# A change to a kernel

A Trainium2 kernel in Tile for eight cores. Each change is traced through the code before it is run; then its result is given, and at the end why.

## The reference

~~~python
import numpy as np
import jax
import jax.numpy as jnp
def _softmax(x, axis=-1):
    return jax.nn.softmax(x, axis=axis)
def _gelu(x):
    return jax.nn.gelu(x, approximate=True)
def _silu(x):
    return jax.nn.silu(x)
def _sigmoid(x):
    return jax.nn.sigmoid(x)
def _layernorm(x, axis=-1, eps=1e-05):
    m = jnp.mean(x, axis=axis, keepdims=True)
    v = jnp.var(x, axis=axis, keepdims=True)
    return (x - m) / jnp.sqrt(v + eps)
def _scatter_add(tgt, idx, src, axis=0):
    return tgt.at[idx].add(src)
def _segment_sum(src, seg, n):
    return jax.ops.segment_sum(src, seg, n)
kernel_name = 'mk_seq_postln_d1_jaxref_r8_97cdf3'
def setup_float32(seed: int=0):
    np.random.seed(seed)
    _w = jnp.asarray
    def _L0_attn_setup():
        import jax, jax.numpy as jnp
        import numpy as np
        D = 128
        B, L = (4, 1024)
        EPS = 1e-06
        key = jax.random.key(0)
        ks = jax.random.split(key, 5)
        scale = 0.02
        X = jax.random.normal(ks[0], (B, L, D), dtype=jnp.float32)
        Wq = jax.random.normal(ks[1], (D, D), dtype=jnp.float32) * scale
        Wk = jax.random.normal(ks[2], (D, D), dtype=jnp.float32) * scale
        Wv = jax.random.normal(ks[3], (D, D), dtype=jnp.float32) * scale
        Wc = jax.random.normal(ks[4], (D, D), dtype=jnp.float32) * scale
        return {'X': X, 'Wq': Wq, 'Wk': Wk, 'Wv': Wv, 'Wc': Wc}
    _L0_attn_in = _L0_attn_setup()
    def _L0_ffn_setup():
        import jax, jax.numpy as jnp
        import numpy as np
        B, S, D, F, E, TOP_K = (4, 256, 128, 512, 8, 2)
        LN_EPS = 1e-05
        key = jax.random.key(0)
        ks = jax.random.split(key, 4)
        sc = lambda fan_in: 1.0 / np.sqrt(fan_in)
        return {'x': jax.random.normal(ks[0], (B, S, D), jnp.float32), 'W1': jax.random.normal(ks[1], (E, D, F), jnp.float32) * sc(D), 'b1': jnp.zeros((E, F), jnp.float32), 'W2': jax.random.normal(ks[2], (E, F, D), jnp.float32) * sc(F), 'b2': jnp.zeros((E, D), jnp.float32), 'Wr': jax.random.normal(ks[3], (D, E), jnp.float32) * sc(D), 'br': jnp.zeros((E,), jnp.float32), 'gamma': jnp.ones((D,), jnp.float32), 'beta': jnp.zeros((D,), jnp.float32)}
    _L0_ffn_in = _L0_ffn_setup()
    _d = {'L0_attn_X': _L0_attn_in['X'], 'L0_attn_Wq': _L0_attn_in['Wq'], 'L0_attn_Wk': _L0_attn_in['Wk'], 'L0_attn_Wv': _L0_attn_in['Wv'], 'L0_attn_Wc': _L0_attn_in['Wc'], 'L0_ffn_W1': _L0_ffn_in['W1'], 'L0_ffn_b1': _L0_ffn_in['b1'], 'L0_ffn_W2': _L0_ffn_in['W2'], 'L0_ffn_b2': _L0_ffn_in['b2'], 'L0_ffn_Wr': _L0_ffn_in['Wr'], 'L0_ffn_br': _L0_ffn_in['br'], 'L0_ffn_gamma': _L0_ffn_in['gamma'], 'L0_ffn_beta': _L0_ffn_in['beta']}
    _x0 = _d['L0_attn_X']
    _d['L0_attn_X'] = jax.random.normal(jax.random.fold_in(jax.random.key(0), 1), (8, 256, 128), dtype=_x0.dtype)
    del _x0
    return _d
def reference_float32(L0_attn_X, L0_attn_Wq, L0_attn_Wk, L0_attn_Wv, L0_attn_Wc, L0_ffn_W1, L0_ffn_b1, L0_ffn_W2, L0_ffn_b2, L0_ffn_Wr, L0_ffn_br, L0_ffn_gamma, L0_ffn_beta):
    def _L0_attn_ref(X, Wq, Wk, Wv, Wc):
        import jax, jax.numpy as jnp
        import numpy as np
        D = 128
        B, L = (4, 1024)
        EPS = 1e-06
        V = jnp.einsum('bld,de->ble', X, Wv)
        K = jnp.exp(jnp.einsum('bld,de->ble', X, Wk))
        K_factor = jnp.cumsum(K, axis=1) + EPS
        S = jnp.cumsum(K * V, axis=1) / K_factor
        Q = jax.nn.sigmoid(jnp.einsum('bld,de->ble', X, Wq))
        O = S * Q
        return jnp.einsum('bld,de->ble', O, Wc)
    def _L0_ffn_ref(x, W1, b1, W2, b2, Wr, br, gamma, beta):
        import jax, jax.numpy as jnp
        import numpy as np
        B, S, D, F, E, TOP_K = (4, 256, 128, 512, 8, 2)
        LN_EPS = 1e-05
        b, s, d = x.shape
        e = Wr.shape[1]
        rw = jax.nn.softmax(x.mean(axis=1) @ Wr + br, axis=-1)
        x_flat = x.reshape(-1, d)
        rw_tok = jnp.repeat(rw, s, axis=0)
        tk_w, tk_i = jax.lax.top_k(rw_tok, TOP_K)
        tk_w = jax.nn.softmax(tk_w, axis=-1)
        h = jax.nn.gelu(jnp.einsum('nd,edf->enf', x_flat, W1) + b1[:, None, :], approximate=False)
        expert_out = jnp.einsum('enf,efd->end', h, W2) + b2[:, None, :]
        onehot = jax.nn.one_hot(tk_i, e, dtype=x.dtype)
        cw = jnp.einsum('nk,nke->ne', tk_w, onehot)
        out = jnp.einsum('ne,end->nd', cw, expert_out).reshape(b, s, d)
        y = out + x
        mu = y.mean(axis=-1, keepdims=True)
        var = y.var(axis=-1, keepdims=True)
        return (y - mu) / jnp.sqrt(var + LN_EPS) * gamma + beta
    x = L0_attn_X
    x = _layernorm(x + _L0_attn_ref(x, L0_attn_Wq, L0_attn_Wk, L0_attn_Wv, L0_attn_Wc), axis=-1)
    x = _layernorm(x + _L0_ffn_ref(x, L0_ffn_W1, L0_ffn_b1, L0_ffn_W2, L0_ffn_b2, L0_ffn_Wr, L0_ffn_br, L0_ffn_gamma, L0_ffn_beta), axis=-1)
    return x
_drawn_inputs = setup_float32
def setup_float32(seed=0):
    import zlib
    import numpy as np
    out = dict(_drawn_inputs(seed))
    spreads = {'L0_ffn_b1': (0.0, 0.341),
     'L0_ffn_b2': (0.0, 0.278),
     'L0_ffn_br': (0.0, 0.1),
     'L0_ffn_gamma': (1.0, 0.2),
     'L0_ffn_beta': (0.0, 0.1)}
    factors = {'L0_attn_Wq': 8.0, 'L0_attn_Wk': 8.0, 'L0_attn_Wv': 8.0, 'L0_attn_Wc': 8.0}
    for name, (base, spread) in spreads.items():
        noise = np.random.default_rng([zlib.crc32(name.encode()), seed]).standard_normal(out[name].shape)
        drawn = base * np.exp(spread * noise) if base else spread * noise
        out[name] = jnp.asarray(drawn.astype(out[name].dtype))
    for name, factor in factors.items():
        out[name] = (out[name] * factor).astype(out[name].dtype)
    return out
def setup_inputs():
    return {k: jnp.asarray(v).astype(jnp.bfloat16) for k, v in setup_float32(0).items()}
def reference(**inputs):
    out = reference_float32(**{k: v.astype(jnp.float32) for k, v in inputs.items()})
    return jax.tree.map(lambda v: v.astype(jnp.bfloat16), out)
~~~

## The kernel

This version passes the check below.

~~~python
from concourse import bass, mybir
from concourse.libnrt import (
    PhysicalAddress,
    get_dma_mask_from_physical,
    logical_to_physical_core_id,
)
AF = mybir.ActivationFunctionType
OP = mybir.AluOpType
F32 = mybir.dt.float32
BF = mybir.dt.bfloat16
U32 = mybir.dt.uint32
ET = mybir.EngineType
def input_shard_spec():
    return {"L0_attn_X": (("core_a", "core_b", "hbm"), None, None)}
def kernel(tc, ins, outs):
    nc = tc.nc
    out = outs[0]
    X = ins["L0_attn_X"]
    P = 128
    with (
        tc.sbuf_pool(name="sb", bufs=1) as sb,
        tc.psum_pool(name="ps", bufs=1) as ps,
    ):
        def T(shape, dt, name):
            return sb.tile(shape, dt, name=name, tag=name)
        def PT(shape, dt, name, tag):
            return ps.tile(shape, dt, name=name, tag=tag)
        every = T([P, 2, 4, 2, P], BF, "every")
        mine = T([P, 2, P], BF, "mine")
        ident = T([P, P], BF, "ident")
        cen = T([P, P], BF, "cen")
        ones = T([P, P], BF, "ones")
        ui = T([P, P], BF, "ui")
        us = T([P, P], BF, "us")
        epsln = T([P, 1], F32, "epsln")
        half = T([P, 1], F32, "half")
        x = T([P, 2, P], BF, "x")
        wk = T([P, P], BF, "wk")
        wv = T([P, P], BF, "wv")
        wq = T([P, P], BF, "wq")
        wc = T([P, P], BF, "wc")
        wr = T([P, 8], BF, "wr")
        brz = T([P, 8], BF, "brz")
        b1z = T([P, 256], BF, "b1z")
        b2z = T([P, P], BF, "b2z")
        bez = T([P, P], BF, "bez")
        gam = T([P, P], BF, "gam")
        w1 = T([P, 8 * 512], BF, "w1")
        w1v = w1[:].rearrange("d (e f) -> d e f", e=8)
        w2 = T([P, 8, 2, 256], BF, "w2")
        w2f = w2[:].rearrange("f e g c -> f (e g c)")
        manual = tc.manual_schedule()
        manual.__enter__()
        nc.sync.dma_start(out=x[:], in_=X[0].rearrange("(p j) d -> p j d", j=2))
        nc.sync.dma_start(out=wk[:], in_=ins["L0_attn_Wk"][:, :])
        nc.sync.dma_start(out=wq[:], in_=ins["L0_attn_Wq"][:, :])
        nc.sync.dma_start(out=wv[:], in_=ins["L0_attn_Wv"][:, :])
        nc.scalar.preload_act_table_set("natural_log_exp_and_others")
        for q in range(4):
            e2 = slice(2 * q, 2 * q + 2)
            nc.sync.dma_start(out=w1v[:, e2], in_=ins["L0_ffn_W1"][e2].rearrange("e d f -> d e f"))
        for q in range(4):
            e2 = slice(2 * q, 2 * q + 2)
            nc.sync.dma_start(out=w2[:, e2],
                              in_=ins["L0_ffn_W2"][e2].rearrange("e (g f b) d -> f e g (b d)", b=2, g=2))
        nc.vector.memset(ident[:], 0.0)
        nc.vector.memset(ones[:], 1.0)
        nc.vector.memset(epsln[:], 1e-5)
        nc.vector.memset(half[:], 0.5)
        for t in (brz, b1z, b2z, bez):
            nc.vector.memset(t[:], 0.0)
        nc.gpsimd.dma_start(out=wc[:], in_=ins["L0_attn_Wc"][:, :])
        nc.gpsimd.affine_select(out=ident[:], in_=ident[:], pattern=[[-1, P]],
                                compare_op=OP.not_equal, fill=1.0, base=0, channel_multiplier=1)
        nc.gpsimd.dma_start(out=wr[:], in_=ins["L0_ffn_Wr"][:, :])
        nc.gpsimd.affine_select(out=ui[:], in_=ones[:], pattern=[[1, P]],
                                compare_op=OP.is_ge, fill=0.0, base=0, channel_multiplier=-1)
        nc.gpsimd.affine_select(out=us[:], in_=ones[:], pattern=[[1, P]],
                                compare_op=OP.is_gt, fill=0.0, base=0, channel_multiplier=-1)
        nc.gpsimd.dma_start(out=b1z[0:16, :], in_=ins["L0_ffn_b1"].rearrange("e (g f) -> (e g) f", g=2))
        nc.gpsimd.dma_start(out=brz[0:1, :], in_=ins["L0_ffn_br"][:].unsqueeze(0))
        nc.gpsimd.dma_start(out=bez[0:1, :], in_=ins["L0_ffn_beta"][:].unsqueeze(0))
        nc.gpsimd.dma_start(out=gam[:], in_=ins["L0_ffn_gamma"][:].unsqueeze(0).to_broadcast([P, P]))
        nc.gpsimd.dma_start(out=b2z[0:8, :], in_=ins["L0_ffn_b2"][:, :])
        xtp = [PT([P, P], BF, f"xtp{j}", ("b0", "b3")[j]) for j in range(2)]
        xT = T([P, 2, P], BF, "xT")
        for j in range(2):
            nc.tensor.transpose(xtp[j][:], x[:, j], ident[:])
        for j in range(2):
            nc.vector.tensor_copy(xT[:, j], xtp[j][:])
        nc.vector.tensor_scalar(cen[:], ident[:], -1.0 / P, None, OP.add)
        kp = [PT([P, P], F32, f"kp{j}", ("b1", "b4")[j]) for j in range(2)]
        for j in range(2):
            nc.tensor.matmul(kp[j][:], xT[:, j], wk[:], start=True, stop=True)
        qp = PT([P, 2, P], F32, "qp", "b2")
        nc.tensor.matmul(qp[:], wq[:], xT[:], start=True, stop=True)
        vp = PT([P, 2, P], F32, "vp", "b7")
        for j in range(2):
            nc.tensor.matmul(vp[:, j], xT[:, j], wv[:], start=True, stop=True)
        K = T([P, 2, P], BF, "K")
        for j in range(2):
            nc.scalar.activation(K[:, j], kp[j][:], AF.Exp)
        eq = T([P, 2, P], F32, "eq")
        nc.scalar.activation(eq[:], qp[:], AF.Exp, scale=-1.0)
        wneg = T([P, P], F32, "wneg")
        wm = T([P, 1], F32, "wm")
        nc.scalar.activation(wneg[:], wc[:], AF.Copy, scale=-(2.0 ** -47), accum_out=wm[:])
        wcs = T([P, P], BF, "wcs")
        nc.scalar.activation(wcs[:], wc[:], AF.Identity, scale=2.0 ** -40, bias=wm[:])
        e1 = T([P, 2, P], F32, "e1")
        nc.vector.tensor_scalar(e1[:], eq[:], 2.0 ** 40, 1.0, OP.min, OP.add)
        KV = T([P, 2, P], BF, "KV")
        nc.vector.tensor_tensor(KV[:, 0], K[:, 0], vp[:, 0], OP.mult)
        cd = [PT([P, P], F32, f"cd{j}", ("b3", "b1")[j]) for j in range(2)]
        cn = [PT([P, P], F32, f"cn{j}", ("b5", "b6")[j]) for j in range(2)]
        z = [PT([P, P], F32, f"z{j}", ("b0", "b4")[j]) for j in range(2)]
        def cums(dst, src):
            nc.tensor.matmul(dst[0][:], src[:, 0], ui[:], start=True, stop=False)
            nc.tensor.matmul(dst[0][:], src[:, 1], us[:], start=False, stop=True)
            nc.tensor.matmul(dst[1][:], src[:, 0], ui[:], start=True, stop=False)
            nc.tensor.matmul(dst[1][:], src[:, 1], ui[:], start=False, stop=True)
        cums(cd, K)
        for j in range(2):
            nc.tensor.matmul(z[j][:], xT[:, j], cen[:], start=True, stop=False)
        wT = PT([P, P], BF, "wT", "b2")
        nc.tensor.transpose(wT[:], wcs[:], ident[:])
        den = T([P, 2, P], F32, "den")
        lnd = T([P, 2, P], F32, "lnd")
        rden = T([P, 2, P], F32, "rden")
        O = T([P, 2, P], BF, "O")
        for j in range(2):
            nc.vector.scalar_tensor_tensor(den[:, j], cd[j][:], 1e-6, e1[:, j], OP.add, OP.mult)
        for j in range(2):
            nc.scalar.activation(lnd[:, j], den[:, j], AF.Ln, scale=2.0 ** -40)
        for j in range(2):
            nc.scalar.activation(rden[:, j], lnd[:, j], AF.Exp, scale=-1.0)
        nc.vector.tensor_tensor(KV[:, 1], K[:, 1], vp[:, 1], OP.mult)
        cums(cn, KV)
        fl = PT([P, P], F32, "fl", "b7")
        def fill(n):
            for _ in range(n):
                nc.tensor.matmul(fl[:], ones[:], ident[:], start=True, stop=True)
        wTs = T([P, P], BF, "wTs")
        nc.vector.tensor_copy(wTs[:], wT[:])
        ab = PT([P, 2, 8], F32, "ab", "b3")
        nc.tensor.matmul(ab[:, 0], cen[:], wr[:], start=True, stop=True)
        nc.tensor.matmul(ab[:, 1], wTs[:], wr[:], start=True, stop=True)
        abh = T([P, 2, 8], BF, "abh")
        abl = T([P, 2, 8], BF, "abl")
        nc.vector.tensor_copy(abh[:], ab[:])
        fill(5)
        for j in range(2):
            nc.vector.tensor_tensor(O[:, j], rden[:, j], cn[j][:], OP.mult)
            nc.tensor.matmul(z[j][:], O[:, j], wcs[:], start=False, stop=True)
        nc.vector.tensor_tensor(abl[:], ab[:], abh[:], OP.subtract)
        zw = PT([P, 2, 8], F32, "zw", "b1")
        for j in range(2):
            nc.tensor.matmul(zw[:, j], xT[:, j], abh[:, 0], start=True, stop=False)
            nc.tensor.matmul(zw[:, j], xT[:, j], abl[:, 0], start=False, stop=False)
            nc.tensor.matmul(zw[:, j], O[:, j], abh[:, 1], start=False, stop=False)
            nc.tensor.matmul(zw[:, j], O[:, j], abl[:, 1], start=False, stop=True)
        zws = T([P, 2, 8], F32, "zws")
        nc.scalar.activation(zws[:], zw[:], AF.Copy, scale=1.0 / 256)
        st = T([P, 2, 6], F32, "st")
        mv = T([P, 2, 2], F32, "mv")
        lv = T([P, 2], F32, "lv")
        rs = T([P, 2], F32, "rs")
        x1 = T([P, 2, P], BF, "x1")
        for j in range(2):
            nc.vector.bn_stats(st[:, j], z[j][:])
        for j in range(2):
            nc.vector.bn_aggr(mv[:, j], st[:, j])
        nc.scalar.activation(lv[:], mv[:, :, 1], AF.Ln, bias=epsln[:])
        nc.scalar.activation(rs[:], lv[:], AF.Exp, scale=-0.5)
        nc.scalar.preload_act_table_set("gelu_and_others")
        for j in range(2):
            nc.vector.tensor_scalar(x1[:, j], z[j][:], rs[:, j:j + 1], None, OP.mult)
        lg = PT([P, 8], F32, "lg", "b2")
        nc.tensor.matmul(lg[:], ones[:], brz[:], start=True, stop=False)
        fill(7)
        for j in range(2):
            nc.tensor.matmul(lg[:], rs[:, j:j + 1].to_broadcast([P, P]), zws[:, j], start=False, stop=(j == 1))
        fill(2)
        x1p = PT([P, 2, P], BF, "x1p", "b3")
        x1T = T([P, 256], BF, "x1T")
        for j in range(2):
            nc.tensor.transpose(x1p[:, j], x1[:, j], ident[:])
        fill(6)
        mx = T([P, 8], F32, "mx")
        nc.vector.max(mx[:], lg[:])
        ix = T([P, 8], U32, "ix")
        nc.vector.max_index(ix[:], mx[:], lg[:])
        dl = T([P, 8], F32, "dl")
        nc.vector.tensor_scalar(dl[:], mx[:], mx[:, 0:1], 0.5, OP.subtract, OP.mult)
        nc.vector.tensor_copy(x1T[:].rearrange("d (j s q) -> d s j q", j=2, s=2),
                              x1p[:].rearrange("d s (q j) -> d s j q", j=2))
        y = [PT([P, P], F32, f"y{j}", ("b5", "b6")[j]) for j in range(2)]
        xa = PT([P, 2, P], F32, "xa", "b7")
        for j in range(2):
            nc.tensor.matmul(y[j][:], x1T[:, j * P:(j + 1) * P], ident[:], start=True, stop=False)
        why = "max_index over eight values gives 0..7"
        def reg(k, eng):
            return nc.values_load(ix[0:1, k:k + 1], engines=[eng], min_val=0, max_val=7,
                                  skip_runtime_bounds_check_because=why)
        th = T([P, 8], F32, "th")
        nc.scalar.activation(th[:], dl[:], AF.Tanh)
        w1s = T([P, 2, 512], BF, "w1s")
        eg = [reg(k, ET.Pool) for k in range(2)]
        for k in range(2):
            nc.gpsimd.tensor_copy(w1s[:, k], w1[:, bass.ds(eg[k] * 512, 512)])
        ev = [reg(0, ET.DVE), None]
        omt = T([P, 8], F32, "omt")
        nc.vector.tensor_scalar(omt[:], th[:], -1.0, 1.0, OP.mult, OP.add)
        rom = T([P, 8], F32, "rom")
        nc.vector.reciprocal(rom[:], omt[:])
        ex = T([P, 8], F32, "ex")
        sume = T([P, 1], F32, "sume")
        nc.vector.scalar_tensor_tensor(ex[:], th[:], 1.0, rom[:], OP.add, OP.mult, accum_out=sume[:])
        rsum = T([P, 1], F32, "rsum")
        nc.vector.reciprocal(rsum[:], sume[:])
        dp = T([P, 1], F32, "dp")
        nc.vector.scalar_tensor_tensor(dp[:], ex[:, 0:1], ex[:, 1:2], rsum[:], OP.subtract, OP.mult)
        ev[1] = reg(1, ET.DVE)
        hp = {}
        h = {}
        def hidden(j, k, ep):
            c = 2 * j + k
            hp[c] = PT([P, 2, 2, P], F32, f"hp{c}", ("b0", "b4", "b2", "b3")[c])
            h[c] = T([P, 2, 2, P], BF, f"h{c}")
            pick = ident[:, bass.ds(ep * 2, 2)].unsqueeze(2).to_broadcast([P, 2, P])
            for b in range(2):
                nc.tensor.matmul(hp[c][:, :, b], b1z[:].rearrange("r (f b) -> r f b", b=2)[:, :, b], pick,
                                 start=(b == 0), stop=False)
            for i in range(4):
                if j == 0:
                    cols = w1[:].rearrange("d (c b) -> d c b", b=2)[:, bass.ds(ep * 256 + (i // 2) * P, P), i % 2]
                else:
                    cols = w1s[:, k, (i // 2) * 256:(i // 2 + 1) * 256].rearrange("d (f b) -> d f b", b=2)[:, :, i % 2]
                nc.tensor.matmul(hp[c][:, i // 2, i % 2], cols, x1T[:, j * P:(j + 1) * P], start=False, stop=(i == 3))
        def gelu(c):
            nc.scalar.activation(h[c][:], hp[c][:], AF.Gelu)
        w2s = T([P, 2, 512], BF, "w2s")
        def outp(j, k):
            c = 2 * j + k
            for i in range(4):
                nc.tensor.matmul(y[j][:], h[c][:, i // 2, i % 2], w2s[:, k, i * P:(i + 1) * P], start=False,
                                 stop=(k == 1 and i == 3))
        cw = T([P, 1], BF, "cw")
        def outb(j):
            nc.tensor.matmul(y[j][:], cw[:].to_broadcast([P, P]), b2z[:], start=False, stop=False)
        ep = [None, None]
        ep[0] = reg(0, ET.PE)
        hidden(0, 0, ep[0])
        ep[1] = reg(1, ET.PE)
        hidden(0, 1, ep[1])
        gelu(0)
        tw = T([P, 1], F32, "tw")
        nc.scalar.activation(tw[:], dp[:], AF.Tanh, scale=0.5)
        w01 = T([P, 2], F32, "w01")
        nc.vector.tensor_scalar(w01[:, 0:1], tw[:], 0.5, 0.5, OP.mult, OP.add)
        nc.vector.tensor_scalar(w01[:, 1:2], tw[:], -0.5, 0.5, OP.mult, OP.add)
        for k in range(2):
            nc.vector.tensor_scalar(w2s[:, k], w2f[:, bass.ds(ev[k] * 512, 512)], w01[:, k:k + 1], None, OP.mult)
        cwa = T([P, 2], F32, "cwa")
        for k in range(2):
            nc.gpsimd.tensor_tensor(cwa[:, k:k + 1], ident[:, bass.ds(eg[k], 1)], w01[:, k:k + 1], OP.mult)
        nc.gpsimd.tensor_tensor(cw[:], cwa[:, 0:1], cwa[:, 1:2], OP.add)
        gelu(1)
        hidden(1, 0, ep[0])
        gelu(2)
        for j in range(2):
            nc.tensor.matmul(xa[:, j], x1T[:, j * P:(j + 1) * P], ident[:], start=True, stop=False)
            nc.tensor.matmul(xa[:, j], ones[:], bez[:], start=False, stop=True)
        hidden(1, 1, ep[1])
        gelu(3)
        outp(0, 0)
        outb(0)
        outp(0, 1)
        outp(1, 0)
        outb(1)
        outp(1, 1)
        nc.scalar.preload_act_table_set("sqrt_and_others")
        st2 = T([P, 2, 6], F32, "st2")
        mv2 = T([P, 2, 2], F32, "mv2")
        s2 = T([P, 2], F32, "s2")
        es2 = T([P, 2], F32, "es2")
        g = T([P, 2, P], F32, "g")
        v = T([P, 2, P], F32, "v")
        st3 = T([P, 2, 6], F32, "st3")
        mv3 = T([P, 2, 2], F32, "mv3")
        r3 = T([P, 2], F32, "r3")
        t2 = T([P, 2], F32, "t2")
        s3 = T([P, 2], F32, "s3")
        def c(j):
            return slice(j, j + 1)
        def stat_y(j):
            nc.vector.bn_stats(st2[:, j], y[j][:])
            nc.vector.bn_aggr(mv2[:, j], st2[:, j])
            if j == 0:
                nc.vector.tensor_scalar(t2[:, c(j)], mv2[:, j, 1:2], 1e-5, None, OP.add)
                nc.gpsimd.tensor_tensor(s2[:, c(j)], t2[:, c(j)], half[:], OP.pow)
            else:
                nc.scalar.activation(s2[:, c(j)], mv2[:, j, 1:2], AF.Sqrt, bias=epsln[:])
        def make_g(j):
            nc.vector.scalar_tensor_tensor(g[:, j], y[j][:], mv2[:, j, 0:1], gam[:], OP.subtract, OP.mult)
            nc.vector.tensor_scalar(es2[:, c(j)], mv2[:, j, 1:2], 1e-5, 1e-5, OP.add, OP.mult)
        def make_v(j):
            nc.vector.scalar_tensor_tensor(v[:, j], xa[:, j], s2[:, c(j)], g[:, j], OP.mult, OP.add)
        def finish(j):
            nc.vector.reciprocal(r3[:, c(j)], s3[:, c(j)])
            nc.vector.tensor_scalar(mine[:, j], v[:, j], mv3[:, j, 0:1], r3[:, c(j)], OP.subtract, OP.mult)
        def root3(j):
            nc.scalar.activation(s3[:, c(j)], mv3[:, j, 1:2], AF.Sqrt, bias=es2[:, c(j)])
        stat_y(0)
        make_g(0)
        stat_y(1)
        make_v(0)
        make_g(1)
        nc.vector.bn_stats(st3[:, 0], v[:, 0])
        make_v(1)
        nc.vector.bn_aggr(mv3[:, 0], st3[:, 0])
        root3(0)
        nc.vector.bn_stats(st3[:, 1], v[:, 1])
        nc.vector.bn_aggr(mv3[:, 1], st3[:, 1])
        root3(1)
        finish(0)
        finish(1)
        manual.__exit__(None, None, None)
        o = out.rearrange("(m h) (q j s) d -> (h q) j m (s d)", h=2, j=2, s=2)
        with tc.collective(replica_groups=[list(range(8))], shared_outs=[every[:]], sems=4) as cc:
            for j in range(2):
                for arm in tc.SwitchCoreId([ET.Pool] if j == 0 else [ET.Pool, ET.SP], n=512):
                    rank = arm.logical % 8
                    root = logical_to_physical_core_id(arm.logical - rank, arm.node_id_4, trn_type="TRN2")
                    pa = PhysicalAddress.from_phys(root, node_id=arm.node_id_4)
                    mask = get_dma_mask_from_physical(arm.pa.phys, root)
                    far = rank // 4
                    hq = slice(64 * (rank % 2), 64 * (rank % 2) + 64)
                    for t in range(2):
                        cc.remote_dma(every[hq, j, rank // 2, t], mine[64 * t:64 * t + 64, j],
                                      remote_sem=cc.sems[2 * j + far],
                                      pid=pa.pnc, routing_id=pa.rid, dma_engine_mask=mask)
                    if rank == 0 and j == 1:
                        for jj, far in ((0, 0), (0, 1), (1, 0), (1, 1)):
                            total = sum(
                                get_dma_mask_from_physical(
                                    logical_to_physical_core_id(arm.logical + r, arm.node_id_4, trn_type="TRN2"), root
                                ).bit_count()
                                for r in range(4 * far, 4 * far + 4)
                            )
                            m2 = slice(2 * far, 2 * far + 2)
                            part = every[:, jj, m2]
                            cc.wait_inc(cc.sems[2 * jj + far], 2 * total, acquire=[part])
                            nc.sync.dma_start(out=o[:, jj, m2], in_=part.rearrange("q r s d -> q r (s d)"))
~~~

## The check

Each version is built for the chip and then run in the instruction-level simulator with its race detector on. The run must end, and the outputs must be finite and agree with the reference within bounds. A version can fail by a data race, a semaphore race, a deadlock, NaN or inf, wrong values, a read of memory that it has not written, or a refusal by the build. The simulator fills memory that was never written with NaN and refuses most reads of bytes that still belong to an earlier tile. Tile gives a tile its slot at its first write; tiles of one tag take their slots in the order in which the code first writes them, while other ready work may be reordered; a deadlock over slots is found when the kernel is built. The race detector takes semaphore waits and drains, with what follows from them, as order. Queue order serves between TensorE's matmuls and transposes, except in the row-tile case below; on another engine it does not order a compute instruction's write after an earlier compute instruction's read, whatever the distance. It also counts as data races, when nothing orders them, two engines on one PSUM bank and 32-partition quadrant, reads included; two matmuls from different row tiles of one tiling mode into one bank and quadrant; and two Pool instructions in which different Q7 cores both read or both write the same 16 partitions, the cores being counted from each operand's start partition. A wait on an engine's compute instruction covers its earlier compute instructions. Most reads of SBUF or PSUM bytes last written under another tensor's name are refused, padding included.

## Change 1, to the kernel above

~~~diff
--- before.py
+++ after.py
@@ -56,32 +56,38 @@
         nc.sync.dma_start(out=wq[:], in_=ins["L0_attn_Wq"][:, :])
         nc.sync.dma_start(out=wv[:], in_=ins["L0_attn_Wv"][:, :])
         nc.scalar.preload_act_table_set("natural_log_exp_and_others")
-        for q in range(4):
+        nc.sync.dma_start(out=wc[:], in_=ins["L0_attn_Wc"][:, :])
+        def load_w1(q):
             e2 = slice(2 * q, 2 * q + 2)
             nc.sync.dma_start(out=w1v[:, e2], in_=ins["L0_ffn_W1"][e2].rearrange("e d f -> d e f"))
-        for q in range(4):
+        def load_w2(q):
             e2 = slice(2 * q, 2 * q + 2)
             nc.sync.dma_start(out=w2[:, e2],
                               in_=ins["L0_ffn_W2"][e2].rearrange("e (g f b) d -> f e g (b d)", b=2, g=2))
+        load_w1(0)
+        nc.sync.dma_start(out=wr[:], in_=ins["L0_ffn_Wr"][:, :])
+        load_w1(1)
+        nc.sync.dma_start(out=brz[0:1, :], in_=ins["L0_ffn_br"][:].unsqueeze(0))
+        load_w1(2)
+        nc.sync.dma_start(out=b1z[0:16, :], in_=ins["L0_ffn_b1"].rearrange("e (g f) -> (e g) f", g=2))
+        load_w1(3)
+        nc.sync.dma_start(out=bez[0:1, :], in_=ins["L0_ffn_beta"][:].unsqueeze(0))
+        for q in range(4):
+            load_w2(q)
+        nc.sync.dma_start(out=b2z[0:8, :], in_=ins["L0_ffn_b2"][:, :])
+        nc.sync.dma_start(out=gam[:], in_=ins["L0_ffn_gamma"][:].unsqueeze(0).to_broadcast([P, P]))
         nc.vector.memset(ident[:], 0.0)
         nc.vector.memset(ones[:], 1.0)
         nc.vector.memset(epsln[:], 1e-5)
         nc.vector.memset(half[:], 0.5)
         for t in (brz, b1z, b2z, bez):
             nc.vector.memset(t[:], 0.0)
-        nc.gpsimd.dma_start(out=wc[:], in_=ins["L0_attn_Wc"][:, :])
         nc.gpsimd.affine_select(out=ident[:], in_=ident[:], pattern=[[-1, P]],
                                 compare_op=OP.not_equal, fill=1.0, base=0, channel_multiplier=1)
-        nc.gpsimd.dma_start(out=wr[:], in_=ins["L0_ffn_Wr"][:, :])
         nc.gpsimd.affine_select(out=ui[:], in_=ones[:], pattern=[[1, P]],
                                 compare_op=OP.is_ge, fill=0.0, base=0, channel_multiplier=-1)
         nc.gpsimd.affine_select(out=us[:], in_=ones[:], pattern=[[1, P]],
                                 compare_op=OP.is_gt, fill=0.0, base=0, channel_multiplier=-1)
-        nc.gpsimd.dma_start(out=b1z[0:16, :], in_=ins["L0_ffn_b1"].rearrange("e (g f) -> (e g) f", g=2))
-        nc.gpsimd.dma_start(out=brz[0:1, :], in_=ins["L0_ffn_br"][:].unsqueeze(0))
-        nc.gpsimd.dma_start(out=bez[0:1, :], in_=ins["L0_ffn_beta"][:].unsqueeze(0))
-        nc.gpsimd.dma_start(out=gam[:], in_=ins["L0_ffn_gamma"][:].unsqueeze(0).to_broadcast([P, P]))
-        nc.gpsimd.dma_start(out=b2z[0:8, :], in_=ins["L0_ffn_b2"][:, :])
         xtp = [PT([P, P], BF, f"xtp{j}", ("b0", "b3")[j]) for j in range(2)]
         xT = T([P, 2, P], BF, "xT")
         for j in range(2):
@@ -112,8 +118,11 @@
         KV = T([P, 2, P], BF, "KV")
         nc.vector.tensor_tensor(KV[:, 0], K[:, 0], vp[:, 0], OP.mult)
         cd = [PT([P, P], F32, f"cd{j}", ("b3", "b1")[j]) for j in range(2)]
-        cn = [PT([P, P], F32, f"cn{j}", ("b5", "b6")[j]) for j in range(2)]
         z = [PT([P, P], F32, f"z{j}", ("b0", "b4")[j]) for j in range(2)]
+        fl = [PT([P, P], F32, "fl0", "b6")]
+        def fill(n):
+            for _ in range(n):
+                nc.tensor.matmul(fl[0][:], ones[:], ident[:], start=True, stop=True)
         def cums(dst, src):
             nc.tensor.matmul(dst[0][:], src[:, 0], ui[:], start=True, stop=False)
             nc.tensor.matmul(dst[0][:], src[:, 1], us[:], start=False, stop=True)
@@ -123,7 +132,9 @@
         for j in range(2):
             nc.tensor.matmul(z[j][:], xT[:, j], cen[:], start=True, stop=False)
         wT = PT([P, P], BF, "wT", "b2")
+        fill(3)
         nc.tensor.transpose(wT[:], wcs[:], ident[:])
+        fill(3)
         den = T([P, 2, P], F32, "den")
         lnd = T([P, 2, P], F32, "lnd")
         rden = T([P, 2, P], F32, "rden")
@@ -135,11 +146,9 @@
         for j in range(2):
             nc.scalar.activation(rden[:, j], lnd[:, j], AF.Exp, scale=-1.0)
         nc.vector.tensor_tensor(KV[:, 1], K[:, 1], vp[:, 1], OP.mult)
+        cn = [PT([P, P], F32, f"cn{j}", ("b5", "b6")[j]) for j in range(2)]
         cums(cn, KV)
-        fl = PT([P, P], F32, "fl", "b7")
-        def fill(n):
-            for _ in range(n):
-                nc.tensor.matmul(fl[:], ones[:], ident[:], start=True, stop=True)
+        fl[0] = PT([P, P], F32, "fl1", "b7")
         wTs = T([P, P], BF, "wTs")
         nc.vector.tensor_copy(wTs[:], wT[:])
         ab = PT([P, 2, 8], F32, "ab", "b3")
@@ -147,12 +156,13 @@
         nc.tensor.matmul(ab[:, 1], wTs[:], wr[:], start=True, stop=True)
         abh = T([P, 2, 8], BF, "abh")
         abl = T([P, 2, 8], BF, "abl")
-        nc.vector.tensor_copy(abh[:], ab[:])
-        fill(5)
+        fill(2)
         for j in range(2):
             nc.vector.tensor_tensor(O[:, j], rden[:, j], cn[j][:], OP.mult)
             nc.tensor.matmul(z[j][:], O[:, j], wcs[:], start=False, stop=True)
+        nc.vector.tensor_copy(abh[:], ab[:])
         nc.vector.tensor_tensor(abl[:], ab[:], abh[:], OP.subtract)
+        fill(1)
         zw = PT([P, 2, 8], F32, "zw", "b1")
         for j in range(2):
             nc.tensor.matmul(zw[:, j], xT[:, j], abh[:, 0], start=True, stop=False)
@@ -177,7 +187,7 @@
             nc.vector.tensor_scalar(x1[:, j], z[j][:], rs[:, j:j + 1], None, OP.mult)
         lg = PT([P, 8], F32, "lg", "b2")
         nc.tensor.matmul(lg[:], ones[:], brz[:], start=True, stop=False)
-        fill(7)
+        fill(5)
         for j in range(2):
             nc.tensor.matmul(lg[:], rs[:, j:j + 1].to_broadcast([P, P]), zws[:, j], start=False, stop=(j == 1))
         fill(2)
@@ -192,8 +202,8 @@
         nc.vector.max_index(ix[:], mx[:], lg[:])
         dl = T([P, 8], F32, "dl")
         nc.vector.tensor_scalar(dl[:], mx[:], mx[:, 0:1], 0.5, OP.subtract, OP.mult)
-        nc.vector.tensor_copy(x1T[:].rearrange("d (j s q) -> d s j q", j=2, s=2),
-                              x1p[:].rearrange("d s (q j) -> d s j q", j=2))
+        nc.vector.tensor_copy(x1T[:].rearrange("d (j s q) -> d s q j", j=2, s=2),
+                              x1p[:].rearrange("d s (q j) -> d s q j", j=2))
         y = [PT([P, P], F32, f"y{j}", ("b5", "b6")[j]) for j in range(2)]
         xa = PT([P, 2, P], F32, "xa", "b7")
         for j in range(2):
@@ -303,7 +313,7 @@
                 nc.scalar.activation(s2[:, c(j)], mv2[:, j, 1:2], AF.Sqrt, bias=epsln[:])
         def make_g(j):
             nc.vector.scalar_tensor_tensor(g[:, j], y[j][:], mv2[:, j, 0:1], gam[:], OP.subtract, OP.mult)
-            nc.vector.tensor_scalar(es2[:, c(j)], mv2[:, j, 1:2], 1e-5, 1e-5, OP.add, OP.mult)
+            nc.gpsimd.tensor_scalar(es2[:, c(j)], mv2[:, j, 1:2], 1e-5, 1e-5, OP.add, OP.mult)
         def make_v(j):
             nc.vector.scalar_tensor_tensor(v[:, j], xa[:, j], s2[:, c(j)], g[:, j], OP.mult, OP.add)
         def finish(j):
@@ -311,6 +321,7 @@
             nc.vector.tensor_scalar(mine[:, j], v[:, j], mv3[:, j, 0:1], r3[:, c(j)], OP.subtract, OP.mult)
         def root3(j):
             nc.scalar.activation(s3[:, c(j)], mv3[:, j, 1:2], AF.Sqrt, bias=es2[:, c(j)])
+        nb = T([P, 1], F32, "nb")
         stat_y(0)
         make_g(0)
         stat_y(1)
@@ -321,34 +332,35 @@
         nc.vector.bn_aggr(mv3[:, 0], st3[:, 0])
         root3(0)
         nc.vector.bn_stats(st3[:, 1], v[:, 1])
+        nc.vector.reciprocal(r3[:, 0:1], s3[:, 0:1])
+        nc.gpsimd.tensor_scalar(nb[:], mv3[:, 0, 0:1], r3[:, 0:1], -1.0, OP.mult, OP.mult)
         nc.vector.bn_aggr(mv3[:, 1], st3[:, 1])
         root3(1)
-        finish(0)
+        nc.scalar.activation(mine[:, 0], v[:, 0], AF.Identity, scale=r3[:, 0:1], bias=nb[:])
         finish(1)
         manual.__exit__(None, None, None)
         o = out.rearrange("(m h) (q j s) d -> (h q) j m (s d)", h=2, j=2, s=2)
         with tc.collective(replica_groups=[list(range(8))], shared_outs=[every[:]], sems=4) as cc:
-            for j in range(2):
-                for arm in tc.SwitchCoreId([ET.Pool] if j == 0 else [ET.Pool, ET.SP], n=512):
-                    rank = arm.logical % 8
-                    root = logical_to_physical_core_id(arm.logical - rank, arm.node_id_4, trn_type="TRN2")
-                    pa = PhysicalAddress.from_phys(root, node_id=arm.node_id_4)
-                    mask = get_dma_mask_from_physical(arm.pa.phys, root)
-                    far = rank // 4
-                    hq = slice(64 * (rank % 2), 64 * (rank % 2) + 64)
+            for arm in tc.SwitchCoreId([ET.Pool, ET.SP], n=512):
+                rank = arm.logical % 8
+                root = logical_to_physical_core_id(arm.logical - rank, arm.node_id_4, trn_type="TRN2")
+                pa = PhysicalAddress.from_phys(root, node_id=arm.node_id_4)
+                mask = get_dma_mask_from_physical(arm.pa.phys, root)
+                hq = slice(64 * (rank % 2), 64 * (rank % 2) + 64)
+                for j in range(2):
                     for t in range(2):
                         cc.remote_dma(every[hq, j, rank // 2, t], mine[64 * t:64 * t + 64, j],
-                                      remote_sem=cc.sems[2 * j + far],
+                                      remote_sem=cc.sems[2 * j + rank // 4],
                                       pid=pa.pnc, routing_id=pa.rid, dma_engine_mask=mask)
-                    if rank == 0 and j == 1:
-                        for jj, far in ((0, 0), (0, 1), (1, 0), (1, 1)):
+                if rank == 0:
+                    for j in range(2):
+                        for far in range(2):
                             total = sum(
                                 get_dma_mask_from_physical(
                                     logical_to_physical_core_id(arm.logical + r, arm.node_id_4, trn_type="TRN2"), root
                                 ).bit_count()
                                 for r in range(4 * far, 4 * far + 4)
                             )
-                            m2 = slice(2 * far, 2 * far + 2)
-                            part = every[:, jj, m2]
-                            cc.wait_inc(cc.sems[2 * jj + far], 2 * total, acquire=[part])
-                            nc.sync.dma_start(out=o[:, jj, m2], in_=part.rearrange("q r s d -> q r (s d)"))
+                            part = every[:, j, 2 * far:2 * far + 2]
+                            cc.wait_inc(cc.sems[2 * j + far], 2 * total, acquire=[part])
+                            nc.sync.dma_start(out=o[:, j, 2 * far:2 * far + 2], in_=part.rearrange("q r s d -> q r (s d)"))
~~~

### Trace

1. The hunks, in diff order.
 - Input loads: `wc`, `wr`, `brz`, `b1z`, `bez`, `b2z` and `gam` move from `nc.gpsimd.dma_start` after the memsets to `nc.sync.dma_start` before them. The W1 and W2 loops become `load_w1(q)` and `load_w2(q)`, interleaved with those loads.
 - `cn` (tags b5, b6) is created later. `fl` becomes a list, first `fl0` on b6, then `fl1` on b7.
 - `fill(3)` is added on each side of the `wT` transpose (b2).
 - The `abh` copy moves behind the two `O` products. Fill counts become 2, 1 and 5.
 - The `x1T` copy walks `d s q j` instead of `d s j q`.
 - `es2` moves to Pool. A new `nb` [P,1] F32 appears, `r3[:, 0:1]` is computed earlier, and `mine[:, 0]` is written by ScalarE.
 - The collective uses one `SwitchCoreId` instead of two, with the same four semaphores.

2. Input loads, coverage. `load_w1(0..3)` and `load_w2(0..3)` cover e2 = 0:2, 2:4, 4:6, 6:8, as the loops did. `wc`, `wr` and `gam` are written whole by one DMA each, with no memset on any of them. Source and destination are both bfloat16 (`setup_inputs` casts the inputs), so no cast is asked of the SP queue, and the Trainium skill's DMA page restricts only cast and accumulate to GpSimd. These loads are legal.

3. Input loads, the padded tiles. Question: who writes `brz`, `b1z`, `b2z`, `bez` last before they are read? The old order was `for t in (brz, b1z, b2z, bez): nc.vector.memset(t[:], 0.0)` and then the Pool DMAs into `brz[0:1, :]`, `b1z[0:16, :]`, `bez[0:1, :]`, `b2z[0:8, :]`.
 In the new code the four DMAs come first, and the unchanged loop `nc.vector.memset(t[:], 0.0)` comes after `gam`'s load. The memset covers `t[:]`, all 128 partitions, so it overlaps the DMA rows. Dependencies follow the order in which the code issues accesses, so each memset is a write after the DMA's write and waits for it. That is ordered, hence not a data race, but the final content is zero everywhere.
 By trip: t = brz zeros row 0, which held `br`. t = b1z zeros rows 0..15, which held `b1`. t = b2z zeros rows 0..7, which held `b2`. t = bez zeros row 0, which held `beta`. No later line loads any of the four, because the Pool DMAs that did so are deleted.

4. Effect of step 3. The readers are `nc.tensor.matmul(lg[:], ones[:], brz[:], ...)`, the `b1z` matmuls in `hidden`, `outb` with `b2z`, and `xa` with `bez`. Each now adds zero.
 The inputs are not zero: `spreads` draws b1 with 0.341, b2 with 0.278, br with 0.1 and beta with 0.1. A b2 loss, weighted by two softmax weights, is an error of around 0.2 per element before normalising. Losing b1 shifts every Gelu input by about a third. Losing br can change which experts a batch picks. The outputs are layer-normalised to unit scale, so this is far beyond bfloat16 rounding. The values stay finite, since zeros enter only sums.

5. Does the memset wait hang anything? The SP loads wait on no compute: each tile has its own tag and slot, and these DMAs are its first writes. VectorE's memset of `b2z` waits for a load behind W2, which delays the `xT` copy, but no load depends on VectorE. `ident` and `ones` are set before that loop, so the Pool selects proceed. Only time is lost.

6. `fl0` on b6. First writes on tag b6 in code order: `fl0` by the first `fill(3)`, then `cn1` by `cums(cn, KV)`, then `y1`. The last `fl0` write is the second `fill(3)`, before `cums(cn, KV)`. After `fl[0] = PT(..., "fl1", "b7")`, no fill touches `fl0`. Both writers of the bank are full-row TensorE matmuls in queue order, and `cn1` starts with `start=True`. The slot closes.

7. `fl1` on b7. `vp` is read last by `nc.vector.tensor_tensor(KV[:, 1], K[:, 1], vp[:, 1], OP.mult)`, ahead of the first `fill(2)`. `cums(cn, KV)` on TensorE already needs that KV, so no cycle forms. `xa` is first written after the last `fill(6)`. The fills read `ones` and `ident`, both ready long before.

8. The `wT` neighbours: `fill(3)` writes b6 while `wT` goes to b2, whose earlier tile `qp` is last read by `eq`'s Exp. Nothing in the fills needs `wT`.

9. The `abh` move. VectorE now runs O0, O1, then `abh`, then `abl`. `ab` sits in b3, and the next b3 tile is `x1p`, written much later. TensorE order is ab, fill(2), z0, z1, fill(1), zw; the z matmuls need only O, and zw waits for `abh` and `abl`. `O` needs `cn`, issued before. There is no cycle, and `ab` is written by then.

10. `x1T` copy. Both views were reordered alike, from `d s j q` to `d s q j`, with extents 128, 2, 64, 2. Element (s, q, j) goes from x1p column 2q+j of half s to x1T column 128j+64s+q, as before. The mapping is unchanged.

11. Tail operands. `es2` on Pool reads `mv2`, which is SBUF, so the Trainium skill's rule that GpSimd cannot touch PSUM is not met. `nb` is (mean × r3) × −1 from `mv3[:, 0, 0:1]` and `r3[:, 0:1]`, both in SBUF. The bn_aggr for j=0 and the inserted `nc.vector.reciprocal(r3[:, 0:1], s3[:, 0:1])` come before it, and `s3[:, 0:1]` comes from `root3(0)`. ScalarE then computes Identity(v·r3 + nb) = (v − mean)·r3, which is what `finish(0)` gave. A per-partition scale and bias are legal for ACTIVATE, and Identity follows the `wcs` use of the same function.

12. ScalarE order: root3(0), root3(1), then the `mine[:, 0]` activation. root3(1) needs `es2[:, 1]` and `mv3[:, 1]`, neither of which depends on that activation. `finish(1)` fills `mine[:, 1]`, so both halves are written before the sends.

13. Collective. Each rank sends j = 0, 1 and t = 0, 1 with `remote_sem=cc.sems[2 * j + rank // 4]`. Sem 0 receives ranks 0..3 for j=0, two sends each, and the wait is `2 * total` over r = 0..3. Sem 3 receives ranks 4..7 for j=1, with the same formula. The pairs (j, far) visit indices 0, 1, 2, 3 once each, and destinations `every[hq, j, rank // 2, t]` are disjoint: rank 7 writes partitions 64..127, slot 3. `part` is acquired before each output DMA. The semaphore counts match.

14. Weighing. One fault is found, certain on every schedule: the zeroing memsets now follow the loads of `brz`, `b1z`, `b2z` and `bez`, and the dependency order itself enforces the overwrite. Nothing in steps 5 to 13 gives a race, hang, NaN or refusal ahead of it. The forecast is a run to the end with finite outputs that lack br, b1, b2 and beta.

Verdict before the run: it gives wrong values (chance of passing: 3 in 100).

### Result

The version gave wrong values.

~~~text
AssertionError: relative error 1.881557e-01 > 2e-2
assert 0.18815573075062877 < 0.02
~~~

## Trying a fix

Step 3 found it: the zeroing loop now follows the SP loads of `brz`, `b1z`, `b2z` and `bez`. The relative error 0.18815573075062877 against 0.02 is the lost biases of step 4. The repair has to put the memsets ahead of the four loads.

~~~diff
--- before.py
+++ after.py
@@ -65,4 +65,6 @@
             nc.sync.dma_start(out=w2[:, e2],
                               in_=ins["L0_ffn_W2"][e2].rearrange("e (g f b) d -> f e g (b d)", b=2, g=2))
+        for t in (brz, b1z, b2z, bez):
+            nc.vector.memset(t[:], 0.0)
         load_w1(0)
         nc.sync.dma_start(out=wr[:], in_=ins["L0_ffn_Wr"][:, :])
@@ -81,6 +83,4 @@
         nc.vector.memset(epsln[:], 1e-5)
         nc.vector.memset(half[:], 0.5)
-        for t in (brz, b1z, b2z, bez):
-            nc.vector.memset(t[:], 0.0)
         nc.gpsimd.affine_select(out=ident[:], in_=ident[:], pattern=[[-1, P]],
                                 compare_op=OP.not_equal, fill=1.0, base=0, channel_multiplier=1)
~~~

Each of the four tiles is zeroed whole before its rows are loaded, so the biases survive and the padding stays zero. The SP loads now wait for memsets that wait for nothing, so no cycle forms. Tiles, slots and semaphore counts are unchanged. The remaining risk is a second value fault hidden under the lost biases, but the `x1T` mapping and the `nb` arithmetic recount correctly. Chance of passing: 93 in 100.

The patched version passed the check.

The pass confirms that the order of the memsets and the four loads was the fault, and no second one shows; the patched version was not run on a chip. The patch cures it. It gives up the independence of the SP queue from VectorE: the loads of the four tiles now wait for the memsets. All else in the change stays. Putting each memset just before its own load would mend it as well.

## Why change 1 failed

The rule comes from the code's order: of a load and a memset that overlap in one tile, Tile makes the later one wait for the earlier, and the later one's bytes stay. Before the change these tiles were protected because their Pool loads stood after the loop. A chip would be harmed too, since the program itself orders the zeros last. The share of each bias in the error was not run.

The trace in hindsight. Steps 3 and 4 decided it, and they hold. The pass of the patched version, which keeps the rest of the change, agrees with steps 6 to 13 in the simulator. Step 4's sizes per bias are estimates, not run.

To carry over. When loads or memsets are moved, check each destination that is also zeroed or padded by a memset: a load into part of the tile must still come, in code order, after a memset that covers the bytes it loads.
